# A change to a kernel

A Trainium2 kernel in raw Bass. Each change is traced through the code before it is run; then its result is given, and at the end why.

## The inputs

From the reference program:

~~~python
kernel_name = 'mk_decoder_postln_d1_seqx_r8_446aa3'
~~~

The reference program's inputs, by name, type and shape:

~~~text
x: float32 [8, 256, 128]
ctx_1024: float32 [8, 512, 128]
mask_BxS2_bk0: bool [8, 512]
L0_attn_q_proj_weight: float32 [128, 128]
L0_attn_k_proj_weight: float32 [128, 128]
L0_attn_v_proj_weight: float32 [128, 128]
L0_attn_o_proj_weight: float32 [128, 128]
L0_xattn_g1: float32 [128]
L0_xattn_b1: float32 [128]
L0_xattn_g2: float32 [128]
L0_xattn_b2: float32 [128]
L0_xattn_Wq: float32 [128, 1024]
L0_xattn_Wkv: float32 [128, 2048]
L0_xattn_Wout: float32 [1024, 128]
L0_ffn_w_router: float32 [128, 8]
L0_ffn_w1: float32 [8, 128, 256]
L0_ffn_w3: float32 [8, 128, 256]
L0_ffn_w2: float32 [8, 256, 128]
L0_ffn_sw1: float32 [128, 256]
L0_ffn_sw3: float32 [128, 256]
L0_ffn_sw2: float32 [256, 128]
~~~

## The kernel

This version passes the check below. Parts that the changes do not touch are left out, as marked.

~~~python
from contextlib import ExitStack
from functools import partial
import concourse.bass as bass
from concourse import mybir
ALU = mybir.AluOpType
ACT = mybir.ActivationFunctionType
AX = mybir.AxisListType
F32 = mybir.dt.float32
F32R = mybir.dt.float32r
U8 = mybir.dt.uint8
U32 = mybir.dt.uint32
P = 128
BANK = 512
SLOTS = 3
O_BANK = 2 * SLOTS
BIG = 1e30
EPS = 1e-5
class Shared:
    pass
class Order:
    def __init__(self, batches, units, starts):
        self.batches = batches
        due = []
        for kind, (count, first) in starts.items():
            for i in range(count):
                at = first + i * units / count
                due.append((at % units, kind, int(-(at // units)), i))
        due.sort(key=lambda d: d[0])
        self.steps = [d[1:] for d in due]
        assert all(-1 <= rel <= 1 for _, rel, _ in self.steps)
    def window(self, w):
        return [s for s in self.steps if 0 <= w + s[1] < self.batches]
    def run(self, engine, emit, unroll):
        def one(w, value):
            for kind, rel, i in self.window(w):
                emit(kind, value + rel, (w + rel) % 2, i)
        one(-1, -1)
        one(0, 0)
        with engine.Fori(0, (self.batches - 2) // unroll) as turn:
            for n in range(unroll):
                one(1 + n, turn * unroll + 1 + n)
        one(self.batches - 1, self.batches - 1)
        one(self.batches, self.batches)
class Turns:
    def __init__(self, order, kinds, places):
        self.batches, self.places = order.batches, places
        self.mine = [s for s in order.steps if s[0] in kinds]
        assert len(self.mine) % places == 0
        self.at = {(kind, i): n for n, (kind, _, i) in enumerate(self.mine)}
    def place(self, kind, i):
        return self.at[kind, i] % self.places
    def before(self, kind, batch, i):
        while True:
            n = self.at[kind, i]
            rel = self.mine[n][1]
            kind, rel2, i = self.mine[n - self.places]
            batch = batch + (rel2 - rel - (n < self.places))
            if not isinstance(batch, int) or 0 <= batch < self.batches:
                return kind, batch, i
            if batch < -2:
                return None
def hold(dve, place):
    dve.memset(place, 0.0)
def wait(engine, semaphore, count):
    if not isinstance(count, int) or count > 0:
        engine.wait_ge(semaphore, count)
def decoder_layer(nc, x, ctx, mask, wq, wk, wv, wo, g1, b1, g2, b2, xwq, xwkv, xwout,
                  w_router, w1, w3, w2, sw1, sw3, sw2, out):
    B, S, D = x.shape
    C = ctx.shape[1]
    T = S // P
    CT = C // P
    KT = CT + T
    KEYS = C + S
    SH = 16
    SD = D // SH
    SG = 4
    XH = 16
    XD = xwq.shape[1] // XH
    PAIRS = XH // 2
    INNER = XH * XD
    E, _, HID = w1.shape
    HB = HID // P
    NE = E + 1
    assert D == P and XD == 64 and SD == 8 and S == 2 * P and HB == 2
    top = ExitStack()
    def sem(name):
        return top.enter_context(nc.semaphore(name))
    def sb(stack, name, shape, dt=F32):
        return stack.enter_context(nc.sbuf_tensor(name, shape, dt))
    with top:
        ps = top.enter_context(nc.psum_tensor("ps", [P, 8, BANK], F32))
        def slot(s, n=2 * BANK, at=0):
            return ps[:, 2 * s:2 * s + 2, :].rearrange("p a b -> p (a b)")[:, at:at + n]
        ident = sb(top, "ident", [P, P])
        ones = sb(top, "ones", [P, S])
        state = sb(top, "state", [P, B * T, D])
        stats = sb(top, "stats", [P, B * KT, 6])
        mean = sb(top, "mean", [P, B * KT])
        rstd = sb(top, "rstd", [P, B * KT])
        var = sb(top, "var", [P, B * KT])
        tmp = sb(top, "tmp", [P, B * KT])
        gb = sb(top, "gb", [P, 4])
        w_rt = sb(top, "w_rt", [P, E])
        w_up = sb(top, "w_up", [P, 2, NE, HID])
        w_down = sb(top, "w_down", [P, NE, HB, D])
        cross = ExitStack()
        top.enter_context(cross)
        ctx_all = sb(cross, "ctx_all", [P, B * CT, D])
        keep_all = sb(cross, "keep_all", [P, B, C // 4], U32)
        wk_hi = sb(cross, "wk_hi", [P, INNER], F32R)
        wk_lo = sb(cross, "wk_lo", [P, INNER], F32R)
        wv_hi = sb(cross, "wv_hi", [P, INNER], F32R)
        wv_lo = sb(cross, "wv_lo", [P, INNER], F32R)
        wq_hi = sb(cross, "wq_hi", [P, INNER], F32R)
        wq_lo = sb(cross, "wq_lo", [P, INNER], F32R)
        wout = sb(cross, "wout", [P, PAIRS, D])
        m = Shared()
        m.x, m.ctx, m.mask, m.wq, m.wk, m.wv = x, ctx, mask, wq, wk, wv
        m.wo, m.g1, m.b1, m.g2, m.b2, m.xwq = wo, g1, b1, g2, b2, xwq
        m.xwkv, m.xwout, m.w_router, m.w1, m.w3, m.w2 = xwkv, xwout, w_router, w1, w3, w2
        m.sw1, m.sw3, m.sw2, m.B, m.S, m.D = sw1, sw3, sw2, B, S, D
        m.T, m.C, m.CT, m.KT, m.KEYS, m.SH = T, C, CT, KT, KEYS, SH
        m.SD, m.SG, m.XH, m.XD, m.PAIRS, m.INNER = SD, SG, XH, XD, PAIRS, INNER
        m.E, m.NE, m.HID, m.HB, m.ident, m.ones = E, NE, HID, HB, ident, ones
        m.state, m.stats, m.mean, m.rstd, m.gb, m.w_rt = state, stats, mean, rstd, gb, w_rt
        m.ctx_all, m.keep_all, m.wk_hi, m.wk_lo, m.wv_hi, m.wv_lo = ctx_all, keep_all, wk_hi, wk_lo, wv_hi, wv_lo
        m.wq_hi, m.wq_lo, m.wout, m.w_up, m.w_down = wq_hi, wq_lo, wout, w_up, w_down
        m.loaded_up, m.loaded_down = sem("loaded_up"), sem("loaded_down")
        self_attention(nc, sem, sb, ps, m)
        normalize(nc, sem, "n1", B * T, state, stats, mean, rstd, var, tmp, T, CT, KT, whole=True, again=True)
        cross_attention(nc, sem, sb, ps, slot, m)
        normalize(nc, sem, "n2", B * T, state, stats, mean, rstd, var, tmp, T, CT, KT)
        cross.close()
        experts(nc, sem, sb, ps, slot, m)
        normalize(nc, sem, "n3", B * T, state, stats, mean, rstd, var, tmp, T, CT, KT, out=out)
def normalize(nc, sem, name, tiles, state, stats, mean, rstd, var, tmp, T, CT, KT,
              whole=False, again=False, out=None):
    chain = sem(name + "_chain")
    var_ready = sem(name + "_var_ready")
    std_ready = sem(name + "_std_ready")
    bias_ready = sem(name + "_bias_ready")
    act_tiles = sem(name + "_act_tiles")
    stored = sem(name + "_stored")
    rows = stats[:, :, :].rearrange("p (b k) s -> p b k s", k=KT)
    def per_tile(a, everything):
        v = a[:, :].rearrange("p (b k) -> p b k", k=KT)
        return v if everything else v[:, :, CT:KT]
    rounds = [whole] + [False] * again
    with nc.Block() as block:
        @block.vector
        def _(dve):
            count = [0]
            def link(instruction):
                count[0] += 1
                instruction.then_inc(chain, 1)
                dve.wait_ge(chain, count[0])
            def moments(everything):
                st = rows if everything else rows[:, :, CT:KT, :]
                me, ve, mo, vo = (st[:, :, :, i] for i in (1, 2, 4, 5))
                m, v, t = (per_tile(a, everything) for a in (mean, var, tmp))
                link(dve.tensor_tensor(t, me, mo, ALU.subtract))
                link(dve.tensor_tensor(t, t, t, ALU.mult))
                link(dve.tensor_tensor(v, ve, vo, ALU.add))
                link(dve.tensor_scalar(v, v, 1.0 / P, EPS, ALU.mult, ALU.add))
                link(dve.tensor_scalar(t, t, 0.25, None, ALU.mult))
                link(dve.tensor_tensor(m, me, mo, ALU.add))
                link(dve.tensor_scalar(m, m, 0.5, None, ALU.mult))
                dve.tensor_tensor(v, v, t, ALU.add).then_inc(var_ready, 1)
            def reciprocal_root(n, everything):
                v, t, r = (per_tile(a, everything) for a in (var, tmp, rstd))
                dve.wait_ge(std_ready, n)
                link(dve.reciprocal(r, r))
                link(dve.tensor_tensor(t, r, r, ALU.mult))
                link(dve.tensor_tensor(t, t, v, ALU.mult))
                link(dve.tensor_scalar(t, t, -0.5, 1.5, ALU.mult, ALU.add))
                link(dve.tensor_tensor(r, r, t, ALU.mult))
            def at(i):
                return (i // T) * KT + CT + i % T
            for n, everything in enumerate(rounds):
                moments(everything)
                reciprocal_root(n + 1, everything)
                if n == 0:
# ... lines 184 to 186 left out
                    for i in range(0, tiles, 2):
                        last = dve.tensor_scalar(state[:, i, :], state[:, i, :], mean[:, at(i):at(i) + 1],
                                                 rstd[:, at(i):at(i) + 1], ALU.subtract, ALU.mult)
                        if out is not None or i == tiles - 2:
                            last.then_inc(chain, 1)
                            count[0] += 1
                    dve.wait_ge(chain, count[0])
                    if again:
                        for i in range(0, tiles, 2):
# ... lines 196 to 201 left out
        def _(act):
            for n, everything in enumerate(rounds):
                act.wait_ge(var_ready, n + 1)
                nc.scalar.activation(per_tile(rstd, everything), per_tile(var, everything),
                                     ACT.Sqrt).then_inc(std_ready, 1)
                if n == 0:
                    act.wait_ge(bias_ready, 1)
                    for i in range(1, tiles, 2):
                        at = (i // T) * KT + CT + i % T
                        nc.scalar.activation(state[:, i, :], state[:, i, :], ACT.Identity, scale=rstd[:, at:at + 1],
                                             bias=tmp[:, at:at + 1]).then_inc(act_tiles, 1)
        if out is not None:
            @block.sync
            def _(sp):
                rows_out = out.rearrange("b (j p) d -> p (b j) d", p=P)
                step = 2 * T
                for i in range(0, tiles, step):
                    sp.wait_ge(chain, 12 + (i + step) // 2)
                    sp.wait_ge(act_tiles, (i + step) // 2)
                    sp.dma_start(rows_out[:, i:i + step, :], state[:, i:i + step, :]).then_inc(stored, 16)
                sp.wait_ge(stored, 16 * (tiles // step))
def self_attention(nc, sem, sb, ps, m):
    B, S, D, T, C, CT, KT = m.B, m.S, m.D, m.T, m.C, m.CT, m.KT
    SH, SD, SG, INNER = m.SH, m.SD, m.SG, m.INNER
    ident, state, stats, gb = m.ident, m.state, m.stats, m.gb
    ctx_all, keep_all, wout, w_rt = m.ctx_all, m.keep_all, m.wout, m.w_rt
    SCALE = float(SD) ** -0.5
    HG = SH // SG
    PV_COLS = 3 * P
    RING = 8
    MASKED = 4
    BANKS = 6
    def bank(s, n=BANK, at=0):
        return ps[:, s, at:at + n]
# ... lines 236 to 274 left out
    cross_lo = sem("a_cross_lo")
    full = {k: sem(f"a_{k}_full") for k in ("T", "K", "Q", "V", "S", "PT", "R", "OUT")}
    xh_done, x_ready = sem("a_xh_done"), sem("a_x_ready")
    kh_done, k_ready = sem("a_kh_done"), sem("a_k_ready")
# ... lines 279 to 291 left out
    def taken(kind, batch, i):
        if kind == "PT":
            return (pt_dve if i % 2 else pt_act), batch * (SH // 2) + i // 2 + 1
        semaphore, per, steps = {
            "T": (x_ready, 1, 1), "K": (k_ready, SG, 1), "Q": (q_ready, SG, 1), "V": (v_ready, T, 1),
            "S": (masked_ready, SH * T, T), "R": (rsum_t_ready, SG, 1), "OUT": (added, 1, 1)}[kind]
        return semaphore, batch * per + (i + 1) * steps
    pe_order = Order(B, SH, {
        "S": (SH, -0.5), "PT": (SH, 4.75), "K": (SG, -3.5), "Q": (SG, -4), "V": (T, -4),
        "T": (1, -5), "R": (SG, 9.75), "PV": (SG, 9.5), "OUT": (1, 24)})
    dve_order = Order(B, SH, {
        "S": (SH, -0.5), "K": (SG, -3.5), "Q": (SG, -4.25), "PT": (SH // 2, 5.5),
        "XLO": (1, -5.25), "RECIP": (SG, 5.75), "NORM": (SG, 10), "OUT": (1, 23.5),
        "STATS": (1, 28), "V": (T, -4.5)})
    act_order = Order(B, SH, {
        "EXP": (SH, 3), "PT": (SH // 2, 6.75), "K": (SG, -1.75), "Q": (SG, -3), "R": (SG, 11.25),
        "T": (1, -3.5)})
    pool_order = Order(B, SH, {
        "Q_HEAD": (SH, 1.25), "WIDE": (SG, 10.75)})
    banks = Turns(pe_order, full, BANKS)
    x_rows = m.x.rearrange("b (j p) d -> b p j d", p=P)
    with nc.Block() as block:
        @block.sync
        def _(sp):
            for i, w in enumerate((m.wq, m.wk, m.wv, m.wo)):
                sp.dma_start(raw[:, i, :], w).then_inc(loaded_w, 16)
            def load(kind, b, par, i):
                wait(sp, added, b - 1)
                wait(sp, loaded_x, 16 * b)
                sp.dma_start(x_in[:, par, :, :], x_rows[b]).then_inc(loaded_x, 16)
            Order(B, SH, {"LOAD": (1, -SH)}).run(sp, load, 2)
            for n, (shared, routed) in enumerate(((m.sw1, m.w1), (m.sw3, m.w3))):
                sp.dma_start(m.w_up[:, n, 0, :], shared).then_inc(m.loaded_up, 16)
# ... lines 325 to 330 left out
        def _(pool):
# ... lines 332 to 335 left out
            pool.affine_select(out=ident[:, :], in_=ident[:, :], compare_op=ALU.not_equal, fill=1.0,
                               base=0, pattern=[[-1, P]], channel_multiplier=1).then_inc(consts, 1)
            pool.affine_select(out=causal[:, P:S], in_=causal[:, P:S], compare_op=ALU.is_ge, fill=BIG,
                               base=0, pattern=[[-1, P]], channel_multiplier=1).then_inc(consts, 1)
            dst = ((m.wk_lo[:, :], raw_kv[:, 0:INNER], m.wk_hi[:, :]),
                   (m.wv_lo[:, :], raw_kv[:, INNER:2 * INNER], m.wv_hi[:, :]),
# ... lines 342 to 345 left out
            def emit(kind, b, par, i):
                if kind == "Q_HEAD":
# ... lines 348 to 350 left out
                    pool.tensor_tensor(q_head[:, i % 4, :], q_parts[:, g % 2, :].bitcast(F32),
                                       head_of[:, i % HG:i % HG + 1].broadcast_to([P, S]),
                                       ALU.mult).then_inc(q_head_ready, 1)
                if kind == "WIDE":
                    n = b * SG + i
                    wait(pool, full["R"], n - 1)
                    pool.wait_ge(rsum_ready, n + 1)
                    src = rsum[:, i % 2, :, :].rearrange("p t h -> p (t h)").unsqueeze(2)
                    pool.tensor_tensor(rsum_wide[:, i % 2, :, :, :].rearrange("p t h c -> p (t h) c"),
                                       m.ones[:, :].rearrange("p (a c) -> p a c", c=32),
                                       src.broadcast_to([P, T * HG, 32]), ALU.mult).then_inc(wide_ready, 1)
            pool_order.run(pool, emit, 2)
        @block.scalar
        def _(act):
# ... lines 365 to 377 left out
            def emit(kind, b, par, i):
# ... lines 379 to 381 left out
                if kind in ("K", "Q"):
# ... lines 383 to 385 left out
                    nc.scalar.activation(round_kq[:, "KQ".index(kind), :], bank(banks.place(kind, i), S),
                                         ACT.Copy).then_inc(done, 1)
                if kind == "EXP":
                    n, g = b * SH + i, i // HG
                    wait(act, full["PT"], n - 3)
                    if i % HG == 0:
                        wait(act, rsum_ready, b * SG + g - 1)
                    for j, (lo, hi) in enumerate(((0, P), (P, PV_COLS))):
                        act.wait_ge(masked_ready, T * n + j + 1)
                        r = i % MASKED
                        nc.scalar.activation(probs[:, i % 4, lo:hi], masked[:, r, lo:hi], ACT.Exp,
                                             scale=-1.0, bias=low[:, r, j:j + 1],
                                             accum_out=sums[:, g % 2, j, i % HG:i % HG + 1]).then_inc(exp_done, 1)
                if kind == "PT":
                    g, h = 2 * i // HG, 2 * i
                    act.wait_ge(full["PT"], b * SH + h + 1)
                    wait(act, pv_done, b * SG + g - 1)
                    nc.scalar.activation(probs_t[:, h % RING, :], bank(banks.place("PT", h), PV_COLS),
                                         ACT.Copy).then_inc(pt_act, 1)
                if kind == "R":
                    act.wait_ge(full["R"], b * SG + i + 1)
                    wait(act, heads_ready, b * SG + i - 1)
                    nc.scalar.activation(rsum_t[:, i % 2, :], bank(banks.place("R", i), S), ACT.Copy).then_inc(rsum_t_ready, 1)
            act_order.run(act, emit, 2)
        @block.vector
        def _(dve):
            count = [0]
            def link(instruction):
                count[0] += 1
                instruction.then_inc(setup, 1)
                dve.wait_ge(setup, count[0])
            dve.memset(vals[:, :, :, :, :], 0.0)
            dve.memset(wo_pad[:, :, :], 0.0)
# ... lines 419 to 440 left out
            def emit(kind, b, par, i):
# ... lines 442 to 462 left out
                if kind == "S":
# ... lines 464 to 468 left out
                    for j, (lo, hi) in enumerate(((0, P), (P, PV_COLS))):
                        dve.tensor_tensor_reduce(masked[:, r, lo:hi], bank(s, hi - lo, j * S),
                                                 causal[:, S - (hi - lo):S], 1.0, 3e38, ALU.add, ALU.min,
                                                 low[:, r, j:j + 1]).then_inc(masked_ready, 1)
                if kind == "PT":
                    g, h = 2 * i // HG, 2 * i + 1
                    dve.wait_ge(full["PT"], b * SH + h + 1)
                    wait(dve, pv_done, b * SG + g - 1)
                    dve.tensor_copy(probs_t[:, h % RING, :], bank(banks.place("PT", h), PV_COLS)).then_inc(pt_dve, 1)
                if kind == "RECIP":
                    n = b * SG + i
                    dve.wait_ge(exp_done, T * HG * (n + 1))
                    wait(dve, wide_ready, n - 1)
                    dve.reciprocal(rsum[:, i % 2, :, :], sums[:, i % 2, :, :]).then_inc(rsum_ready, 1)
                if kind == "NORM":
                    n = b * SG + i
                    dve.wait_ge(rsum_t_ready, n + 1)
                    dve.wait_ge(pv_done, n + 1)
                    if i == 0:
                        wait(dve, full["OUT"], b)
                    dve.tensor_tensor(heads_t[:, i, :], ps[:, O_BANK + i % 2, 0:S], rsum_t[:, i % 2, :],
                                      ALU.mult).then_inc(heads_ready, 1)
                if kind == "OUT":
                    dve.wait_ge(full["OUT"], b + 1)
                    dve.tensor_tensor(state[:, bass.ds(b * T, T), :],
                                      bank(banks.place("OUT", 0), T * D).rearrange("p (t d) -> p t d", t=T),
                                      x_in[:, par, :, :], ALU.add).then_inc(added, 1)
                if kind == "STATS":
# ... lines 497 to 501 left out
                    last.then_inc(measured, 1)
            dve_order.run(dve, emit, 2)
        @block.tensor
        def _(pe):
# ... lines 506 to 515 left out
            def emit(kind, b, par, i):
                if kind in full:
                    s = banks.place(kind, i)
                    earlier = banks.before(kind, b, i)
                    if earlier:
                        wait(pe, *taken(*earlier))
                if kind == "T":
                    pe.wait_ge(loaded_x, 16 * (b + 1))
                    for j in range(T):
                        last = nc.tensor.transpose(bank(s, P, j * P), x_in[:, par, j, :], ident[:, :])
                    last.then_inc(full["T"], 1)
                if kind in ("K", "Q", "V"):
                    pe.wait_ge(weights, 1)
                    pe.wait_ge(x_ready, b + 1)
                if kind in ("K", "Q"):
                    wh, wl = (a[:, i, :, :].rearrange("p r c -> p (r c)")
                              for a in ((ak_hi, ak_lo) if kind == "K" else (aq_hi, aq_lo)))
                    nc.tensor.matmul(bank(s, S), wh, xt_hi[:, par, :], start=True, stop=False)
                    nc.tensor.matmul(bank(s, S), wh, xt_lo[:, par, :], start=False, stop=False)
                    nc.tensor.matmul(bank(s, S), wl, xt_hi[:, par, :], start=False, stop=True).then_inc(full[kind], 1)
                if kind == "V":
                    wh, wl = wt_hi[:, 2, :], wt_lo[:, 2, :]
                    xh, xl = (a[:, par, i * P:(i + 1) * P] for a in (xt_hi, xt_lo))
                    nc.tensor.matmul(bank(s, D), xh, wh, start=True, stop=False)
                    nc.tensor.matmul(bank(s, D), xh, wl, start=False, stop=False)
                    nc.tensor.matmul(bank(s, D), xl, wh, start=False, stop=True).then_inc(full["V"], 1)
                if kind == "S":
                    pe.wait_ge(k_ready, b * SG + i // HG + 1)
                    pe.wait_ge(q_head_ready, b * SH + i + 1)
                    for j in range(T):
                        last = nc.tensor.matmul(bank(s, S, j * S), q_head[:, i % 4, j * P:(j + 1) * P],
                                                k_parts[:, i // HG, :], start=True, stop=True)
                    last.then_inc(full["S"], 1)
                if kind == "PT":
                    pe.wait_ge(exp_done, T * (b * SH + i + 1))
                    for j in range(3):
                        last = nc.tensor.transpose(bank(s, P, j * P), probs[:, i % 4, j * P:(j + 1) * P], ident[:, :])
                    last.then_inc(full["PT"], 1)
                if kind == "PV":
                    n = b * SG + i
                    pe.wait_ge(pt_act, (n + 1) * HG // 2)
                    pe.wait_ge(pt_dve, (n + 1) * HG // 2)
                    pe.wait_ge(v_ready, T * (b + 1))
                    wait(pe, heads_ready, n - 1)
                    for kt, lo in ((0, 0), (1, P)):
                        for j in range(HG):
                            h = i * HG + j
                            last = nc.tensor.matmul(ps[32 * j:32 * j + 32, O_BANK + i % 2, lo:S],
                                                    vals[:, par, kt, h, :],
                                                    probs_t[:, h % RING, kt * S:kt * S + S - lo],
                                                    start=(kt == 0), stop=(kt == 1), skip_group_check=True)
                    last.then_inc(pv_done, 1)
                if kind == "R":
                    pe.wait_ge(wide_ready, b * SG + i + 1)
                    for j in range(T):
                        last = nc.tensor.transpose(bank(s, P, j * P),
                                                   rsum_wide[:, i % 2, j, :, :].rearrange("p h c -> p (h c)"), ident[:, :])
                    last.then_inc(full["R"], 1)
                if kind == "OUT":
                    pe.wait_ge(weights, 2)
                    pe.wait_ge(heads_ready, SG * (b + 1))
                    for j in range(T):
                        for g in range(SG):
                            last = nc.tensor.matmul(bank(s, D, j * D), heads_t[:, g, j * P:(j + 1) * P], wo_t[:, g, :],
                                                    start=(g == 0), stop=(g == SG - 1))
                    last.then_inc(full["OUT"], 1)
            pe_order.run(pe, emit, 2)
    mem.close()
def cross_attention(nc, sem, sb, ps, slot, m):
    B, S, D, T, C, CT, KT, KEYS = m.B, m.S, m.D, m.T, m.C, m.CT, m.KT, m.KEYS
    XH, XD, PAIRS = m.XH, m.XD, m.PAIRS
    ident, state, stats, mean, rstd, gb = m.ident, m.state, m.stats, m.mean, m.rstd, m.gb
    UNITS = XH * T
    Q_SCALE = -float(XD) ** -0.5
    mem = ExitStack()
    bar = sb(mem, "bar", [P, 2, KEYS])
    normed = sb(mem, "normed", [P, KT, D])
    y = sb(mem, "y", [P, KEYS])
    k_raw = sb(mem, "k_raw", [P, KEYS])
    y_hi = sb(mem, "y_hi", [P, 2, KEYS], F32R)
    y_lo = sb(mem, "y_lo", [P, 2, KEYS], F32R)
    vals = sb(mem, "xvals", [P, 2, KT, 4 * XD])
    k_parts = sb(mem, "xk_parts", [P, 2, 2, KEYS], F32R)
    q_parts = sb(mem, "xq_parts", [P, 2, 2, S], F32R)
    masked = sb(mem, "xmasked", [P, 4, KEYS])
    spare = sb(mem, "xspare", [P, 4])
    low = sb(mem, "xlow", [P, 4])
    probs = sb(mem, "xprobs", [P, 4, KEYS])
    sums = sb(mem, "xsums", [P, 4, 2, T])
    rsum = sb(mem, "xrsum", [P, 2, 2, T])
    rsum_wide = sb(mem, "xrsum_wide", [P, 2, T, 2, XD])
    rsum_t = sb(mem, "xrsum_t", [P, 2, S])
    probs_t = sb(mem, "xprobs_t", [P, 4, KT, T, P])
    heads_t = sb(mem, "xheads_t", [P, PAIRS, S])
    bar_zeroed = sem("x_bar_zeroed")
    bar_ready = sem("x_bar_ready")
    normed_ready = sem("x_normed_ready")
    full = {k: sem(f"x_{k}_full") for k in ("TC", "TX", "K", "Q", "V", "S0", "S1", "PT", "R", "OUT")}
    yc_ready, yx_ready = sem("x_yc_ready"), sem("x_yx_ready")
    yh_done, y_split = sem("x_yh_done"), sem("x_y_split")
    k_out = sem("x_k_out")
    kh_done, k_ready = sem("x_kh_done"), sem("x_k_ready")
    qh_done, q_ready = sem("x_qh_done"), sem("x_q_ready")
    v_ready = sem("x_v_ready")
    masked_ready = sem("x_masked_ready")
    exp_done = sem("x_exp_done")
    pt_act, pt_dve = sem("x_pt_act"), sem("x_pt_dve")
    rsum_ready = sem("x_rsum_ready")
    wide_ready = sem("x_wide_ready")
    rsum_t_ready = sem("x_rsum_t_ready")
    pv_done = sem("x_pv_done")
    heads_ready = sem("x_heads_ready")
    added = sem("x_added")
    measured = sem("x_measured")
    def taken(kind, batch, i):
        if kind == "PT":
            return (pt_dve if i % 2 else pt_act), batch * (UNITS // 2) + i // 2 + 1
        if kind in ("S0", "S1"):
            return masked_ready, batch * UNITS + 2 * i + "01".index(kind[1]) + 1
        semaphore, per = {
            "TC": (yc_ready, 1), "TX": (yx_ready, 1), "K": (k_out, PAIRS), "Q": (q_ready, PAIRS),
            "V": (v_ready, PAIRS), "R": (rsum_t_ready, PAIRS), "OUT": (added, 1)}[kind]
        return semaphore, batch * per + i + 1
    pe_order = Order(B, UNITS, {
        "S0": (UNITS // 2, -2.25), "S1": (UNITS // 2, -2.25), "K": (PAIRS, -5.75), "Q": (PAIRS, -7.25), "V": (PAIRS, -4),
        "R": (PAIRS, 5.25), "PV": (PAIRS, 5), "PT": (UNITS, 0.75), "OUT": (1, 37.75),
        "TC": (1, -23), "TX": (1, -26)})
    dve_order = Order(B, UNITS, {
        "S": (UNITS, -1.75), "Q": (PAIRS, -6), "HI": (PAIRS, -4.25), "RECIP": (PAIRS, 2.5),
        "NORM": (PAIRS, 9.25), "PT": (UNITS // 2, 2.25), "OUT": (1, 38.5), "NORMED": (1, -26.75),
        "BAR": (1, -26), "Y": (1, -19)})
    act_order = Order(B, UNITS, {
        "K": (PAIRS, -5), "Q": (PAIRS, -6.75), "V": (PAIRS, -3.25), "R": (PAIRS, 5.5),
        "PT": (UNITS // 2, 1.25), "EXP": (UNITS, -1), "TC": (1, -22.75), "TX": (1, -26)})
    pool_order = Order(B, UNITS, {
        "LO": (PAIRS, -17.5), "WIDE": (PAIRS, -9.25), "Y": (1, -25)})
    NARROW = ("Q", "R", "TX", "OUT")
    wide = Turns(pe_order, [k for k in full if k not in NARROW], SLOTS)
    narrow = Turns(pe_order, NARROW, 1)
    NARROW_BANK, HEADS_BANK = O_BANK, O_BANK + 1
    def narrow_bank(n, at=0):
        return ps[:, NARROW_BANK, at:at + n]
    with nc.Block() as block:
        @block.gpsimd
        def _(pool):
            turns = Turns(pool_order, ("LO", "Y", "WIDE"), 1)
            def finished(kind, batch, i):
                semaphore, per = {"LO": (k_ready, PAIRS), "Y": (y_split, 1), "WIDE": (wide_ready, PAIRS)}[kind]
                return semaphore, batch * per + i + 1
            def emit(kind, b, par, i):
                earlier = turns.before(kind, b, i)
                if earlier:
                    wait(pool, *finished(*earlier))
                if kind == "LO":
                    pool.wait_ge(kh_done, b * PAIRS + i + 1)
                    pool.tensor_tensor(k_parts[:, i % 2, 1, :], k_raw[:, :],
                                       k_parts[:, i % 2, 0, :].bitcast(F32), ALU.subtract).then_inc(k_ready, 1)
                if kind == "Y":
                    pool.wait_ge(yh_done, b + 1)
                    pool.tensor_tensor(y_lo[:, par, :], y[:, :], y_hi[:, par, :].bitcast(F32),
                                       ALU.subtract).then_inc(y_split, 1)
                if kind == "WIDE":
                    n = b * PAIRS + i
                    pool.wait_ge(rsum_ready, n + 1)
                    wait(pool, full["R"], n - 1)
                    for j in range(T):
                        last = pool.tensor_tensor(rsum_wide[:, i % 2, j, :, :],
                                                  m.ones[:, 0:P].rearrange("p (a c) -> p a c", c=XD),
                                                  rsum[:, i % 2, :, j:j + 1].broadcast_to([P, 2, XD]), ALU.mult)
                    last.then_inc(wide_ready, 1)
            pool_order.run(pool, emit, 2)
        @block.scalar
        def _(act):
            def emit(kind, b, par, i):
                if kind in ("TC", "TX"):
                    act.wait_ge(full[kind], b + 1)
                    wait(act, y_split, b)
                    lo, hi, g, ready = {"TC": (0, C, 0, yc_ready), "TX": (C, KEYS, 2, yx_ready)}[kind]
                    nc.scalar.activation(y[:, lo:hi], (narrow_bank(hi - lo) if kind == "TX" else slot(wide.place(kind, 0), hi - lo)), ACT.Identity,
                                         scale=gb[:, g:g + 1], bias=gb[:, g + 1:g + 2]).then_inc(ready, 1)
                if kind == "K":
                    act.wait_ge(full["K"], b * PAIRS + i + 1)
                    wait(act, k_ready, b * PAIRS + i)
                    nc.scalar.activation(k_raw[:, :], slot(wide.place("K", i), KEYS), ACT.Copy).then_inc(k_out, 1)
                if kind == "Q":
                    act.wait_ge(full["Q"], b * PAIRS + i + 1)
                    wait(act, full["S1"], b * XH + 2 * (i - 1))
                    nc.scalar.activation(q_parts[:, i % 2, 0, :], narrow_bank(S),
                                         ACT.Copy, scale=Q_SCALE).then_inc(qh_done, 1)
                if kind == "V":
                    act.wait_ge(full["V"], b * PAIRS + i + 1)
                    wait(act, pv_done, b * PAIRS + i // 2 * 2 - 2)
                    half = slice(i % 2 * (KT // 2), (i % 2 + 1) * (KT // 2))
                    nc.scalar.activation(vals[:, i // 2 % 2, half, :].rearrange("p k c -> p (k c)"),
                                         slot(wide.place("V", i), KT // 2 * 4 * XD), ACT.Copy).then_inc(v_ready, 1)
                if kind == "EXP":
                    pair, n = i // 4, b * UNITS + i
                    wait(act, full["PT"], n - 3)
                    if i % 4 == 0:
                        wait(act, rsum_ready, b * PAIRS + pair - 3)
                    act.wait_ge(masked_ready, n + 1)
                    nc.scalar.activation(probs[:, i % 4, :], masked[:, i % 4, :], ACT.Exp, scale=-1.0,
                                         bias=low[:, i % 4:i % 4 + 1],
                                         accum_out=sums[:, pair % 4, i % 2, i // 2 % 2:i // 2 % 2 + 1]).then_inc(exp_done, 1)
                if kind == "PT":
                    act.wait_ge(full["PT"], b * UNITS + 2 * i + 1)
                    wait(act, pv_done, b * PAIRS + i // 2 - 1)
                    nc.scalar.activation(probs_t[:, 2 * (i // 2 % 2), :, i % 2, :],
                                         slot(wide.place("PT", 2 * i), KEYS).rearrange("p (k t) -> p k t", k=KT),
                                         ACT.Copy).then_inc(pt_act, 1)
                if kind == "R":
                    act.wait_ge(full["R"], b * PAIRS + i + 1)
                    wait(act, heads_ready, b * PAIRS + i - 1)
                    nc.scalar.activation(rsum_t[:, i % 2, :], narrow_bank(S), ACT.Copy).then_inc(rsum_t_ready, 1)
            act_order.run(act, emit, 2)
        @block.vector
        def _(dve):
            dve.memset(bar[:, :, C:KEYS], 0.0).then_inc(bar_zeroed, 1)
            def emit(kind, b, par, i):
                if kind == "NORMED":
                    wait(dve, full["TX"], b)
                    wait(dve, full["TC"], b)
                    for j in range(KT):
                        src = (m.ctx_all[:, bass.ds(b * CT + j, 1), :] if j < CT
                               else state[:, bass.ds(b * T + j - CT, 1), :])
                        last = dve.tensor_scalar(normed[:, j:j + 1, :], src, mean[:, bass.ds(b * KT + j, 1)],
                                                 rstd[:, bass.ds(b * KT + j, 1)], ALU.subtract, ALU.mult)
                    last.then_inc(normed_ready, 1)
                if kind == "BAR":
                    wait(dve, masked_ready, (b - 1) * UNITS)
                    dve.tensor_scalar(bar[:, par:par + 1, 0:C], m.keep_all[:, bass.ds(b, 1), :].bitcast(U8), -BIG, BIG,
                                      ALU.mult, ALU.add).then_inc(bar_ready, 1)
                if kind == "Y":
                    dve.wait_ge(yc_ready, b + 1)
                    dve.wait_ge(yx_ready, b + 1)
                    dve.tensor_copy(y_hi[:, par, :], y[:, :]).then_inc(yh_done, 1)
                if kind == "HI":
                    dve.wait_ge(k_out, b * PAIRS + i + 1)
                    wait(dve, full["S1"], b * XH + 2 * (i - 1))
                    dve.tensor_copy(k_parts[:, i % 2, 0, :], k_raw[:, :]).then_inc(kh_done, 1)
                if kind == "Q":
                    dve.wait_ge(qh_done, b * PAIRS + i + 1)
                    dve.scalar_tensor_tensor(out=q_parts[:, i % 2, 1, :], in0=narrow_bank(S),
                                             scalar=Q_SCALE, in1=q_parts[:, i % 2, 0, :].bitcast(F32),
                                             op0=ALU.mult, op1=ALU.subtract).then_inc(q_ready, 1)
                if kind == "S":
                    n = b * UNITS + i
                    dve.wait_ge(bar_zeroed, 1)
                    if i == 0:
                        dve.wait_ge(bar_ready, b + 1)
                    dve.wait_ge(full["S1"], b * XH + i // 2 + 1)
                    wait(dve, exp_done, n - 3)
                    hold(dve, spare[:, i % 4:i % 4 + 1])
                    dve.tensor_tensor_reduce(masked[:, i % 4, :], slot(wide.place(f"S{i % 2}", i // 2), KEYS), bar[:, par, :], 1.0, 3e38,
                                             ALU.add, ALU.min, low[:, i % 4:i % 4 + 1]).then_inc(masked_ready, 1)
                if kind == "PT":
                    dve.wait_ge(full["PT"], b * UNITS + 2 * i + 2)
                    wait(dve, pv_done, b * PAIRS + i // 2 - 1)
                    dve.tensor_copy(probs_t[:, 2 * (i // 2 % 2) + 1, :, i % 2, :],
                                    slot(wide.place("PT", 2 * i + 1), KEYS).rearrange("p (k t) -> p k t", k=KT)
                                    ).then_inc(pt_dve, 1)
                if kind == "RECIP":
                    n = b * PAIRS + i
                    dve.wait_ge(exp_done, 4 * (n + 1))
                    wait(dve, wide_ready, n - 1)
                    dve.reciprocal(rsum[:, i % 2, :, :], sums[:, i % 4, :, :]).then_inc(rsum_ready, 1)
                if kind == "NORM":
                    n = b * PAIRS + i
                    dve.wait_ge(rsum_t_ready, n + 1)
                    dve.wait_ge(pv_done, n + 1)
                    if i == 0:
                        wait(dve, full["OUT"], b)
                    dve.tensor_tensor(heads_t[:, i, :], ps[:, HEADS_BANK, 0:S], rsum_t[:, i % 2, :],
                                      ALU.mult).then_inc(heads_ready, 1)
                if kind == "OUT":
                    dve.wait_ge(full["OUT"], b + 1)
                    tokens = state[:, bass.ds(b * T, T), :]
                    dve.tensor_tensor(tokens, narrow_bank(T * D).rearrange("p (t d) -> p t d", t=T), tokens,
# ... lines 794 to 797 left out
                    last.then_inc(measured, 1)
            dve_order.run(dve, emit, 2)
        @block.tensor
        def _(pe):
            wk_hi, wk_lo, wv_hi, wv_lo = m.wk_hi, m.wk_lo, m.wv_hi, m.wv_lo
            def emit(kind, b, par, i):
                if kind in full:
# ... lines 805 to 807 left out
                    if earlier:
                        wait(pe, *taken(*earlier))
                if kind in ("TC", "TX"):
                    pe.wait_ge(normed_ready, b + 1)
                    for n, j in enumerate(range(CT) if kind == "TC" else range(CT, KT)):
                        last = nc.tensor.transpose((narrow_bank if kind == "TX" else partial(slot, s))(P, n * P), normed[:, j, :], ident[:, :])
                    last.then_inc(full[kind], 1)
                if kind == "K":
# ... lines 816 to 830 left out
                if kind == "V":
# ... lines 832 to 840 left out
                    last.then_inc(full["V"], 1)
                if kind == "S1":
                    pair, t = i // 2, i % 2
                    pe.wait_ge(k_ready, b * PAIRS + pair + 1)
                    pe.wait_ge(q_ready, b * PAIRS + pair + 1)
                    places = wide.place("S0", i), s
                    for lo, hi in ((0, C), (C, KEYS)):
                        for n, (qp, kp) in enumerate(((0, 0), (0, 1), (1, 0))):
                            for h in range(2):
                                rows = slice(h * XD, (h + 1) * XD)
                                last = nc.tensor.matmul(slot(places[h], hi - lo, lo),
                                                        q_parts[rows, pair % 2, qp, t * P:(t + 1) * P],
                                                        k_parts[rows, pair % 2, kp, lo:hi], start=n == 0, stop=n == 2)
                    last.then_inc(full["S1"], 1)
                if kind == "PT":
                    pe.wait_ge(exp_done, b * UNITS + i + 1)
                    for j in range(KT):
                        last = nc.tensor.transpose(slot(s, P, j * P), probs[:, i % 4, j * P:(j + 1) * P], ident[:, :])
                    last.then_inc(full["PT"], 1)
                if kind == "PV":
                    n = b * PAIRS + i
                    pe.wait_ge(pt_act, 2 * (n + 1))
# ... lines 863 to 873 left out
                if kind == "R":
# ... lines 875 to 878 left out
                    last.then_inc(full["R"], 1)
                if kind == "OUT":
                    pe.wait_ge(heads_ready, PAIRS * (b + 1))
                    for t in range(T):
                        for pair in range(PAIRS):
                            last = nc.tensor.matmul(narrow_bank(D, t * D), heads_t[:, pair, t * P:(t + 1) * P],
                                                    m.wout[:, pair, :], start=(pair == 0), stop=(pair == PAIRS - 1))
                    last.then_inc(full["OUT"], 1)
            pe_order.run(pe, emit, 2)
    mem.close()
def experts(nc, sem, sb, ps, slot, m):
    B, S, D, T, CT, KT, E, NE, HID, HB = m.B, m.S, m.D, m.T, m.CT, m.KT, m.E, m.NE, m.HID, m.HB
    ident, state, stats, w_rt, w_up, w_down = m.ident, m.state, m.stats, m.w_rt, m.w_up, m.w_down
    TILES = B * T
# ... lines 893 to 922 left out
    def taken(kind, batch, i):
        if kind == "H":
            return hidden_ready, batch * NE + i + 1
        return summed, (batch * NE + i + 1) * T
    LAG = 2
    order = Order(B, NE, {"H": (NE, 0), "Y": (NE, LAG)})
    slots = Turns(order, full, SLOTS)
    with nc.Block() as block:
        @block.gpsimd
        def _(pool):
            for e in range(E):
                last = pool.memset(index[:, :, e:e + 1], float(e - E))
            last.then_inc(index_ready, 1)
            for e in range(NE):
                pool.wait_ge(up_hi_done, e + 1)
                pool.tensor_tensor(up_lo[:, :, e, :], w_up[:, :, e, :], up_hi[:, :, e, :].bitcast(F32),
                                   ALU.subtract).then_inc(up_ready, 1)
# ... lines 940 to 951 left out
            def emit(kind, b, par, i):
                if kind == "H":
                    n, s = b * NE + i, slots.place(kind, i)
                    act.wait_ge(full["H"], n + 1)
                    wait(act, hidden_ready, n - 2)
                    nc.scalar.activation(silu[:, i % 3, :],
                                         slot(s, HB * S), ACT.Silu).then_inc(silu_done, 1)
            order.run(act, emit, 1)
        @block.vector
        def _(dve):
            count = [0]
            def link(instruction):
                count[0] += 1
                instruction.then_inc(chain, 1)
                dve.wait_ge(chain, count[0])
            for n in range(TILES // 8):
                cols = slice(n * 8 * P, (n + 1) * 8 * P)
# ... lines 969 to 1062 left out
INPUTS = ["x", "ctx_1024", "mask_BxS2_bk0", "L0_attn_q_proj_weight", "L0_attn_k_proj_weight",
# ... lines 1064 to 1066 left out
def kernel(**inputs):
    import numpy as np
    from concourse import bacc
    from concourse.bass_utils import run_bass_kernel_spmd
    nc = bacc.Bacc("TRN2", target_bir_lowering=False, num_devices=1)
    arrays, args = {}, []
    for name in INPUTS:
# ... lines 1074 to 1077 left out
        args.append(nc.dram_tensor(f"in_{name}", a.shape, mybir.dt.from_np(a.dtype), kind="ExternalInput").ap())
    out = nc.dram_tensor("out", inputs["x"].shape, F32, kind="ExternalOutput").ap()
# ... lines 1080 to 1082 left out
~~~

## The check

Each version is built for the chip and then run in the instruction-level simulator with its race detector on. The run must end, and the outputs must be finite and agree with the reference within bounds. A version can fail by a data race, a semaphore race, a deadlock, NaN or inf, wrong values, a read of memory that it has not written, or a refusal by the build. The simulator fills memory that was never written with NaN and refuses most reads of bytes that still belong to an earlier tile.

## Change 1, to the kernel above

~~~diff
--- before.py
+++ after.py
@@ -41,6 +41,17 @@
                 one(1 + n, turn * unroll + 1 + n)
         one(self.batches - 1, self.batches - 1)
         one(self.batches, self.batches)
+class Sequence(Order):
+    def __init__(self, batches, rounds, counts, pattern):
+        self.batches = batches
+        self.steps = []
+        for p in range(rounds):
+            for kind, n in pattern(p):
+                rel, i = divmod(n, counts[kind])
+                self.steps.append((kind, rel, i))
+        for kind, count in counts.items():
+            assert sorted(i for k, _, i in self.steps if k == kind) == list(range(count)), kind
+        assert all(-1 <= rel <= 1 for _, rel, _ in self.steps)
 class Turns:
     def __init__(self, order, kinds, places):
         self.batches, self.places = order.batches, places
@@ -636,19 +647,45 @@
             "TC": (yc_ready, 1), "TX": (yx_ready, 1), "K": (k_out, PAIRS), "Q": (q_ready, PAIRS),
             "V": (v_ready, PAIRS), "R": (rsum_t_ready, PAIRS), "OUT": (added, 1)}[kind]
         return semaphore, batch * per + i + 1
-    pe_order = Order(B, UNITS, {
-        "S0": (UNITS // 2, -2.25), "S1": (UNITS // 2, -2.25), "K": (PAIRS, -5.75), "Q": (PAIRS, -7.25), "V": (PAIRS, -4),
-        "R": (PAIRS, 5.25), "PV": (PAIRS, 5), "PT": (UNITS, 0.75), "OUT": (1, 37.75),
-        "TC": (1, -23), "TX": (1, -26)})
-    dve_order = Order(B, UNITS, {
-        "S": (UNITS, -1.75), "Q": (PAIRS, -6), "HI": (PAIRS, -4.25), "RECIP": (PAIRS, 2.5),
-        "NORM": (PAIRS, 9.25), "PT": (UNITS // 2, 2.25), "OUT": (1, 38.5), "NORMED": (1, -26.75),
-        "BAR": (1, -26), "Y": (1, -19)})
-    act_order = Order(B, UNITS, {
-        "K": (PAIRS, -5), "Q": (PAIRS, -6.75), "V": (PAIRS, -3.25), "R": (PAIRS, 5.5),
-        "PT": (UNITS // 2, 1.25), "EXP": (UNITS, -1), "TC": (1, -22.75), "TX": (1, -26)})
-    pool_order = Order(B, UNITS, {
-        "LO": (PAIRS, -17.5), "WIDE": (PAIRS, -9.25), "Y": (1, -25)})
+    def pe_round(p):
+        yield from (("S0", 2 * p), ("S1", 2 * p), ("PT", 4 * p - 2), ("Q", p + 1), ("K", p + 1), ("PT", 4 * p - 1),
+                    ("V", p + 1))
+        if p == 4:
+            yield "TC", 1
+        yield from (("S0", 2 * p + 1), ("S1", 2 * p + 1), ("PT", 4 * p), ("PV", p - 1), ("PT", 4 * p + 1), ("R", p - 1))
+        if p == 1:
+            yield "OUT", -1
+        if p == 3:
+            yield "TX", 1
+    def dve_round(p):
+        if p == 2:
+            yield from (("NORMED", 1), ("BAR", 1))
+        if p == 5:
+            yield "Y", 1
+        yield from (("S", 4 * p), ("S", 4 * p + 1), ("PT", 2 * p - 1), ("RECIP", p - 1), ("NORM", p - 2),
+                    ("Q", p + 1), ("HI", p + 1))
+        if p == 2:
+            yield "OUT", -1
+        yield from (("S", 4 * p + 2), ("S", 4 * p + 3), ("PT", 2 * p))
+    def act_round(p):
+        yield "R", p - 2
+        if p == 4:
+            yield "TX", 1
+        yield from (("PT", 2 * p - 1), ("Q", p + 1), ("EXP", 4 * p), ("K", p + 1), ("EXP", 4 * p + 1), ("V", p + 1))
+        if p == 4:
+            yield "TC", 1
+        yield from (("PT", 2 * p), ("EXP", 4 * p + 2), ("EXP", 4 * p + 3))
+    def pool_round(p):
+        if p == 5:
+            yield "Y", 1
+        yield from (("WIDE", p - 1), ("LO", p + 1))
+    once = {"OUT": 1, "TC": 1, "TX": 1}
+    pairs = {"K": PAIRS, "Q": PAIRS, "V": PAIRS, "R": PAIRS}
+    pe_order = Sequence(B, PAIRS, {**once, **pairs, "S0": XH, "S1": XH, "PT": UNITS, "PV": PAIRS}, pe_round)
+    dve_order = Sequence(B, PAIRS, {"S": UNITS, "PT": XH, "Q": PAIRS, "HI": PAIRS, "RECIP": PAIRS, "NORM": PAIRS,
+                                    "OUT": 1, "NORMED": 1, "BAR": 1, "Y": 1}, dve_round)
+    act_order = Sequence(B, PAIRS, {**pairs, "PT": XH, "EXP": UNITS, "TC": 1, "TX": 1}, act_round)
+    pool_order = Sequence(B, PAIRS, {"LO": PAIRS, "WIDE": PAIRS, "Y": 1}, pool_round)
     NARROW = ("Q", "R", "TX", "OUT")
     wide = Turns(pe_order, [k for k in full if k not in NARROW], SLOTS)
     narrow = Turns(pe_order, NARROW, 1)
~~~

### Trace

1. Diff, hunk by hunk.
 - Hunk 1 adds `class Sequence(Order)`, which builds `steps` from an explicit per-round list. It touches no memory.
 - Hunk 2 replaces the four cross-attention orders (`pe_order`, `dve_order`, `act_order`, `pool_order`) by `Sequence` objects of 8 rounds. `emit`, `taken`, `wide` (3 slots), `narrow` (1 bank) and all buffers stay. So program order per engine changes, and through `Turns` so do the slot assignments and the PE waits. Kinds: S0, S1, K, Q, V, R, PV, PT, OUT, TC, TX on PE; their consumers on ACT, DVE and Pool.

2. Does `Sequence` build?
 - With PAIRS=8, XH=16, UNITS=32: PT on PE is 4p-2 to 4p+1, covering all residues mod 32. S0 and S1 are 2p, 2p+1. DVE/ACT PT 2p-1, 2p cover 16; S and EXP cover 32; the p-1, p-2, p+1 items cover 8.
 - `divmod(-2, 32)` = (-1, 30) and `divmod(-1, 1)` = (-1, 0), so every rel lies in -1..1.
 - The wide kinds total 16+16+8+8+32+1 = 81, divisible by 3, so the assertion in `Turns` holds. The inherited `window` and `run` use only `batches` and `steps`. It builds.

3. Do the buffer guards still hold under the new orders? They count completions, not positions.
 - `probs[:, i % 4]`: `wait(act, full["PT"], n - 3)` means unit n-4 has been transposed.
 - `masked`: DVE S has `wait(dve, exp_done, n - 3)`.
 - `sums[pair % 4]`: `rsum_ready` at pair-3.
 - `rsum`: `wide_ready` at n-1; `rsum_wide`: `full["R"]` at n-1; `rsum_t`: `heads_ready` at n-1.
 - `q_parts` and `k_parts`: `full["S1"]` at 2(i-1), which covers pair i-2.
 - Each covers the previous owner of its slot whatever the interleaving, so the remaining question is whether the waits can be met.

4. Wide slots, middle round p (not 4). PE order: S0(2p), S1(2p), PT(4p-2), K, PT(4p-1), V, S0(2p+1), S1(2p+1), PT(4p), PT(4p+1); each waits for the consumer of the item three earlier.
 - K(p+1) waits for S0(2p), that is DVE S(4p), first in DVE's round apart from special items.
 - V waits for PT(4p-2), that is ACT PT(2p-1), early in ACT's round.
 - S0(2p+1) waits for ACT K(p+1). S1(2p+1) waits for DVE PT(2p-1). PT(4p) waits for ACT V.
 - PT(4p+1) waits for DVE S(4p+2), behind DVE Q(p+1) and HI(p+1). Those need ACT Q and K, whose PE sources come earlier in the round.
 - In p=4, TC shifts the chain: PT(4p) then waits for ACT TC, which ACT issues before PT(2p). No cycle here.

5. Narrow bank. PE's narrow list by round:
 - p=0: Q(1), R(-1)
 - p=1: Q(2), R(0), OUT(-1)
 - p=2: Q(3), R(1)
 - p=3: Q(4), R(2), TX(+1)
 - p=4: Q(5), R(3), and so on.
 With one place, each item must wait for the consumer of its direct predecessor.
 - Ordinary case: Q(p+1) waits for ACT R(p-2), first in ACT round p, whose `full["R"]` came from PE in round p-1. Closed.
 - Q(5) after TX waits for `yx_ready`; ACT issues TX in round 4 before its Q(5). Closed.
 - OUT in round 1 waits for ACT R(0), first in ACT round 2. ACT round 1 needs only earlier PE items, and R(0)'s WIDE(0) and RECIP(0) are in round 1. PE OUT also needs `heads_ready` 8b, given by DVE NORM(7) of the previous batch in DVE round 1 (p-2 = -1). Closed.

6. Does Q(3), which follows OUT, have its wait met?
 - `before("Q", b, 3)`: the predecessor in `mine` is OUT with rel2 = -1, and rel = 0, so it returns (OUT, b-1, 0).
 - `taken` gives `"OUT": (added, 1)`, hence `added` at (b-1)+0+1 = b.
 - In batch 0 the predecessor has batch -1, so the loop goes further back and no OUT wait arises. In window 1, b=1, PE waits for `added` ≥ 1 before Q(3).

7. Who raises `added` to 1? DVE's OUT of batch 0, placed in window 1 by `if p == 2: yield "OUT", -1`. DVE round 2 is NORMED, BAR, S(8), S(9), PT(3), RECIP(1), NORM(0), Q(3), HI(3), and only then OUT.
 - DVE Q(3) does `dve.wait_ge(qh_done, b * PAIRS + i + 1)` = 8+3+1 = 12.
 - `qh_done` reaches 12 only through ACT Q(3), behind `act.wait_ge(full["Q"], b * PAIRS + i + 1)` = 12.
 - `full["Q"]` reaches 12 only when PE issues Q(3) of batch 1, which waits for `added` ≥ 1.
 - The ring is PE Q(3) → DVE OUT → (DVE program order) DVE Q(3) → ACT Q(3) → PE Q(3). Each is a blocking wait in one engine's stream. The Trainium skill's PSUM page calls the ScalarE and VectorE queues strict FIFO, so OUT cannot overtake Q(3).

8. Could the old orders have had the same ring? There OUT on PE was at 37.75 (5.75 in the next window) and on DVE at 38.5 (6.5). The next PE Q, i=4, was at 8.75, with its DVE Q at 10. So DVE OUT preceded the DVE Q that depended on it. In the new list it comes after, which is the difference.

9. Left-out lines: the three in PE's `emit` that set `s` and `earlier`. The printed `if earlier: wait(pe, *taken(*earlier))` and `narrow = Turns(pe_order, NARROW, 1)`, together with Q and OUT both using `narrow_bank`, fix the dependence. Without that wait Q(3) would overwrite the bank before OUT was read, so the passing code needs it.

10. Remaining places. Pool's Y(1) at p=5 follows DVE Y at p=5, which needs ACT TX and TC of round 4; this closes. V for pair p+1 needs `pv_done` at most p-1 when p+1 is even, and PV(p-2) is in round p-1; this closes too.

11. Weighing: no memory guard weakens. The ring of step 7 is certain on every schedule, first met at batch 1, round 2 of cross attention. The forecast is a hang there, with PE, ACT and DVE each blocked.

Verdict before the run: it deadlocks (chance of passing: 4 in 100).

### Result

The version deadlocked.

~~~text
DeadlockException: Deadlock detected!
simulate(): machine quiescent with 5 timeline(s) still parked — deadlock:
  Core 0: DVE waits for PE, PE waits for DVE.
  The program has branches, so an instruction said to be still to come may never run.
  Core 0: DVE is stuck at I-6419 (EventSemaphore, just before kernel.py:811): x_PT_full (Sem156) is 39 and must be >= 40. PE I-8597 (Matmult, kernel.py:895) adds 1 on each pass of its loop, and PE is stuck in that loop at I-8877; 97 more instructions would add to it.
  Core 0: PE is stuck at I-8877 (EventSemaphore, just before kernel.py:864): x_added (Sem178) is 0 and must be >= 1. DVE I-6438 (TensorTensor, kernel.py:830) would add 1, but comes 12 instructions after I-6419, where DVE is stuck; 3 more instructions would add to it.
  Core 0: SP is stuck at I-11559 (EventSemaphore): barrier_Pool_Activation_PE_DVE_SP_release (Sem97) is 0 and must be >= 1. PL I-11562 (EventSemaphore) would add 4, but comes 121 instructions after I-4365, where PL is stuck; 3 more instructions would add to it.
  Core 0: ACT is stuck at I-4965 (RegisterAlu, just before kernel.py:740): x_Q_full (Sem152) is 11 and must be >= 12. PE I-8608 (Matmult, kernel.py:866) adds 1 on each pass of its loop, and PE is stuck in that loop at I-8877; 22 more instructions would add to it.
  Core 0: PL is stuck at I-4365 (EventSemaphore, just before kernel.py:719): x_rsum_ready (Sem173) is 9 and must be >= 10. DVE I-6199 (Reciprocal, kernel.py:818) adds 1 on each pass of its loop, and DVE is stuck in that loop at I-6419; 24 more instructions would add to it.
~~~

## Trying a fix

Step 7 found it: PE's `x_added` wait (0, needs 1) is Q(3) behind OUT. DVE parks one ring earlier, at PT(3): `x_PT_full` is 39, needs 40, from PE PT(7), after Q(3). DVE's OUT must precede PT(3); the head of round 2 matches PE's order.

~~~diff
--- before.py
+++ after.py
@@ -660,11 +660,9 @@
     def dve_round(p):
         if p == 2:
-            yield from (("NORMED", 1), ("BAR", 1))
+            yield from (("OUT", -1), ("NORMED", 1), ("BAR", 1))
         if p == 5:
             yield "Y", 1
         yield from (("S", 4 * p), ("S", 4 * p + 1), ("PT", 2 * p - 1), ("RECIP", p - 1), ("NORM", p - 2),
                     ("Q", p + 1), ("HI", p + 1))
-        if p == 2:
-            yield "OUT", -1
         yield from (("S", 4 * p + 2), ("S", 4 * p + 3), ("PT", 2 * p))
     def act_round(p):
~~~

PE's OUT needs NORM(7) from DVE round 1 and ACT R(0), which follows ACT round 1; none of that needs DVE round 2. So `added` rises before PE's Q(3), and PT(7) follows. Counts and buffers stay the same. The other narrow successor, Q(5) after TX, closes, as do the wide waits. The remaining risk is a wait in a left-out line or a race that the deadlock hid. Chance of passing: 88 in 100.

The patched version passed the check.

The run confirms that yielding `("OUT", -1)` at the head of DVE round 2 ends the deadlock, with values and race checks clean; the patched version was not run on a chip. The patch cures the fault and keeps the `Sequence` rounds. NORMED, BAR, S(8) and S(9) now stand behind OUT's wait; the ring asked only that OUT precede PT(3). The removed and added lines are one move. The printed orders show no other place to mend.

## Why change 1 failed

The rule is from the code and the message: a blocking wait holds everything later in that engine's stream. The consumer that frees the single narrow place must therefore not stand behind a wait for work that PE issues after its own wait on that place. Before the change, the old positions, compared in step 8, kept DVE's OUT early enough.

A chip would hang too (not run): the Trainium skill's page on debugging hangs lists an unsatisfiable set of semaphore waits as a usual cause of a kernel hang.

The trace in hindsight. The trace's forecast of a hang was right, and step 7 decided it: it found DVE's OUT too late in round 2. The ring that it gives, "PE Q(3) → DVE OUT → (DVE program order) DVE Q(3) → ACT Q(3) → PE Q(3)", is there in the code, but it is not the one that the run closed, since DVE stopped at PT(3) and never reached Q(3). Step 7 listed PT(3) and did not test its wait. Placing OUT just before Q(3) would remove the ring of step 7 and still deadlock; the patched version puts OUT ahead of PT(3). Step 9 reached the hidden `earlier` lines by inference, and the message's `x_added` wait confirms it. Its reason from the passing code is wrong in one point: there TX (at 6 in the window), not Q(3), follows OUT (at 5.75) on the narrow place.

To carry over. When per-engine issue orders are rewritten around a place that is used again, check that the consumer freeing the place precedes, in its own engine's stream, every instruction waiting, directly or through other engines, for work the producer issues after its wait on that place.
